# A change to a kernel

A Trainium2 kernel in raw Bass. Each change is traced through the code before it is run; then its result is given, and at the end why.

## The inputs

From the reference program:

~~~python
kernel_name = 'mk_seq_postln_d1_jaxref_r8_f2b1ae'
~~~

The reference program's inputs, by name, type and shape:

~~~text
L0_attn_hidden_states: float32 [2, 512, 512]
L0_attn_w_in: float32 [1284, 512]
L0_attn_conv_w: float32 [768, 4]
L0_attn_conv_b: float32 [768]
L0_attn_A_log: float32 [4]
L0_attn_D: float32 [4]
L0_attn_dt_bias: float32 [4]
L0_attn_w_out: float32 [512, 512]
L0_attn_ln1_w: float32 [512]
L0_attn_ln2_w: float32 [512]
L0_attn_gate_w: float32 [1792, 512]
L0_attn_up_w: float32 [1792, 512]
L0_attn_down_w: float32 [512, 1792]
L0_ffn_w_gate: float32 [1376, 512]
L0_ffn_w_up: float32 [1376, 512]
L0_ffn_w_down: float32 [512, 1376]
~~~

## The kernel

This version passes the check below. Parts that the changes do not touch are left out, as marked.

~~~python
from contextlib import ExitStack
import numpy as np
import concourse.bass as bass
from concourse import mybir
F32 = mybir.dt.float32
F32R = mybir.dt.float32r
BF16 = mybir.dt.bfloat16
ALU = mybir.AluOpType
ACT = mybir.ActivationFunctionType
P = 128
NB, L, D = 2, 512, 512
KD = D // P
NC = L // P
NT = NB * NC
H = 4
NX = 2 + H
NZ = H
TAPS = 4
FM = 1792 // P
I = 1376
FF = -(-I // P)
NIN = (NX + NZ) // 2
EPS = 1e-5
RAW = 2 * KD * P
MASKED = -3.0e38
DN_FIRST = 9
def build_schedule():
    steps, loads = [], []
    def load(kind, *which):
        loads.append((kind, *which))
        return ("load", len(loads) - 1)
    def scan_parts(b):
        parts = []
        for r in range(NC + 2):
            enter, leave = [], []
            if 2 <= r:
                enter.append(("norm2", b, r - 2))
                leave.append(("turn2", b, r - 2))
            if 1 <= r <= NC:
                enter.append(("state", b, r - 1))
            if r < NC:
                enter.append(("chunk", b, r))
                leave.append(("decay", b, r))
            if 1 <= r <= NC:
                leave.append(("outproj", b, r - 1))
            parts += [enter, leave]
        return parts
    steps += [("norm1", t) for t in range(NC)] + [("turn1", 0), ("turn1", 1), load("in", 0), ("turn1", 2),
                                                  ("turn1", 3), load("in", 1), load("in", 2)]
    later = [("norm1", t) for t in range(NC, NT)] + [("turn1", t) for t in range(NC, NT)]
    parts = scan_parts(0)
    for j in range(NX + NZ):
        steps.append(("inproj", 0, j))
        if j == 1:
            steps.append(("dt", 0))
        if j == 2:
            steps.append(("dtturn", 0))
        if j in (1, 3):
            steps.append(load("in", 3 + j // 2))
        if j >= 1 and later:
            steps.append(later.pop(0))
        if j >= NX + NZ - 2:
            steps.append(load("out", j - (NX + NZ - 2)))
        if j in (NX, NX + 1, NX + NZ - 1):
            steps += parts.pop(0)
    assert not later
    sums = [("sumgu", f) for f in range(FF)] + [("sumdn", p) for p in range(FF // 2 + 1)]
    steps.append(("dt", 1))
    for j in range(NX + NZ):
        steps.append(("inproj", 1, j))
        if j == 0:
            steps.append(("dtturn", 1))
        if j < NX + NZ - 2:
            steps.append(load(*sums.pop(0)))
        else:
            steps.append(load("gu", 0, j - (NX + NZ - 2)))
        if parts:
            steps += parts.pop(0)
    assert not parts
    parts = scan_parts(1)
    steps += parts.pop(0)
    for f in range(FM):
        steps.append(load("gu", 0, f + 2) if f + 2 < FM else load("dn", 0, f + 2 - FM))
        steps.append(("gateup", 0, f))
        if parts:
            steps += parts.pop(0)
        if sums:
            steps.append(load(*sums.pop(0)))
            if not sums:
                steps.append(("scales",))
        if f >= FM - 2:
            steps.append(("act", 0, f + 2 - FM))
    tern = [("qgu", f) for f in range(FF)] + [("qdn", p) for p in range(FF // 2 + 1)]
    for f in range(FM):
        if f % 2 == 0:
            p = f // 2 + 2
            steps.append(load("dn", 0, p) if p < FM // 2 else load("gu", 1, p - FM // 2))
        if f + 2 < FM:
            steps.append(("act", 0, f + 2))
# ... lines 100 to 143 left out
SCHEDULE, LOADS = build_schedule()
RAW_SLOTS = 3
WST_SLOTS = 3
ACT_SLOTS = 4
IN_ON_DVE = 2
INPROJ = [n for n, w in enumerate(LOADS) if w[0] == "in"]
SPLITS = [n for n, w in enumerate(LOADS) if w[0] in ("out", "gu", "dn")]
STREAMED = [n for n in SPLITS if LOADS[n][0] in ("gu", "dn")]
# ... lines 152 to 154 left out
        kind, at = s[0], s[1:]
# ... lines 156 to 163 left out
        elif kind in ("turn1", "ln1t", "scales", "dtturn"):
# ... lines 165 to 169 left out
        elif kind in ("outproj", "turn2", "ffndown"):
# ... lines 171 to 174 left out
JOB_A, JOB_B = psum_jobs()
def layer_kernel(nc, hidden, w_in, w_dt, conv_w, conv_b, a_log, d_skip, dt_bias, w_out, ln1_w, ln2_w,
                 w_gu, w_dn, f_gu, f_dn, out):
    with ExitStack() as ctx:
        def sb(name, shape, dt=F32, scope=ctx):
            return scope.enter_context(nc.sbuf_tensor(name, shape, dt))
        def sem(name):
            return ctx.enter_context(nc.semaphore(name))
        x = sb("x", [P, NT, D])
        xT_h = sb("xT_h", [P, KD, NB * L], F32R)
        xT_l = sb("xT_l", [P, KD, NB * L], F32R)
        raw = sb("raw", [P, RAW_SLOTS, RAW])
        wst = sb("wst", [P, WST_SLOTS - 1, 2, RAW], F32R)
        ident = sb("ident", [P, P])
        ones = sb("ones", [P, 1], F32R)
        nrm = sb("nrm", [P, 2, D])
        wdt_raw = sb("wdt_raw", [P, KD, H])
        dskip_sb = sb("dskip_sb", [P, H])
        alog_sb = sb("alog_sb", [P, H])
        aneg = sb("aneg", [P, H])
        dtb_sb = sb("dtb_sb", [P, H])
        convw_sb = sb("convw_sb", [P, NX, TAPS])
        convb_sb = sb("convb_sb", [P, NX])
# ... lines 198 to 238 left out
        scan = ExitStack()
# ... lines 240 to 243 left out
        decay = sb("decay", [P, H * P], F32, scan)
        ecs = sb("ecs", [P, H * P], F32, scan)
        xnbn = sb("xnbn", [P, 2 * P], F32, scan)
        xs = sb("xs", [P, H * P], F32, scan)
        state = sb("state", [P, 2, H * P], F32, scan)
        yt = sb("yt", [P, H * P], F32, scan)
        yt_h = sb("yt_h", [P, H * P], F32R, scan)
        yt_l = sb("yt_l", [P, H * P], F32R, scan)
        diag_d = sb("diag_d", [P, H * P], F32, scan)
        maskneg = sb("maskneg", [P, P], F32, scan)
        tri = sb("tri", [P, P], BF16, scan)
        strict = sb("strict", [P, P], F32R, scan)
        until_h = sb("until_h", [P, H * P], F32R, scan)
        until_l = sb("until_l", [P, H * P], F32R, scan)
        ln2_sb = sb("ln2_sb", [P, D], F32, scan)
        scan.close()
        q_gu = sb("q_gu", [P, FF, RAW], F32R)
        q_dn = sb("q_dn", [P, DN_FIRST, D], F32R)
        xbc, sz = (xbc0, xbc1), (sz0, sz1)
        psA = ctx.enter_context(nc.psum_tensor("psA", [P, 4, 512], F32))
        psB = ctx.enter_context(nc.psum_tensor("psB", [P, 4, 512], F32))
        x_loaded = [sem(f"x_loaded{t}") for t in range(NT)]
        ln1_loaded = sem("ln1_loaded")
        consts_loaded = sem("consts_loaded")
# ... lines 268 to 278 left out
        a_done = sem("a_done")
        b_done = sem("b_done")
# ... lines 281 to 289 left out
        dte_out = sem("dte_out")
        dtl_in = sem("dtl_in")
        dtl_out = sem("dtl_out")
        dt_ready = sem("dt_ready")
        conv_begun = sem("conv_begun")
        xbc_ready = sem("xbc_ready")
        decay_ready = sem("decay_ready")
        gend_ready = sem("gend_ready")
        wend_ready = sem("wend_ready")
        xs_ready = sem("xs_ready")
        cs_scaled = sem("cs_scaled")
        yth_done = sem("yth_done")
        y_ready = sem("y_ready")
# ... lines 303 to 316 left out
        def bank_a(job):
            return psA[:, JOB_A[job] % 4, :]
        def bank_b(job):
            return psB[:, JOB_B[job] % 4, :]
        def freed_a(job):
            return a_free[JOB_A[job] % 4], JOB_A[job] // 4 + 1
        def freed_b(job):
            return b_free[JOB_B[job] % 4], JOB_B[job] // 4 + 1
        def heads(tile):
            return tile.rearrange("p (h q) -> p h q", h=H)
        def chunk(c):
            return slice(c * P, (c + 1) * P)
        def load_number(*load):
            return LOADS.index(load)
        def split_count(*load):
            return SPLITS.index(load_number(*load)) + 1
        def in_split(i):
            return (in_low_ready, i + 1) if i < IN_ON_DVE else (in_low_late, i + 1 - IN_ON_DVE)
        def ternary_down(f):
            return q_dn[:, f, :] if f < DN_FIRST else q_dn_end[:, f - DN_FIRST, :]
        def streamed(*load):
            return slot_parts(STREAMED.index(load_number(*load)) % WST_SLOTS)
        def slot_parts(slot):
            tile = wst[:, slot] if slot < WST_SLOTS - 1 else wst_end[:]
            return tile[:, 0, :], tile[:, 1, :]
        def raw_arrived(eng, n):
            eng.wait_ge(raw_loaded[n % RAW_SLOTS], 16 * (n // RAW_SLOTS + 1))
        def split_parts(n):
            kind, *at = LOADS[n]
            if kind == "in":
                return win_h[:, at[0], :], win_l[:, at[0], :]
            if kind == "out":
                return wout_h[:, at[0], :], wout_l[:, at[0], :]
            return slot_parts(STREAMED.index(n) % WST_SLOTS)
        def down_used(n):
            b, f = divmod(n, FM)
            if f == FM - 1:
                return b_done, JOB_B[("down", b, NC - 1)] + 1
            return act_free, (FM - 1) * b + f + 1
        def streamed_used(i):
            kind, b, f = LOADS[STREAMED[i]]
            return (a_done, JOB_A[("u", b, f)] + 1) if kind == "gu" else down_used(FM * b + 2 * f + 1)
        TERN = [n for n, w in enumerate(LOADS) if w[0] in ("qgu", "qdn")]
        SUMS = [n for n, w in enumerate(LOADS) if w[0] in ("sumgu", "sumdn")]
        TURNS = [s for s in SCHEDULE if s[0] in ("turn1", "turn2", "ln1t")]
        NORMS = [s for s in SCHEDULE if s[0] in ("norm1", "outproj", "ln1", "ln2")]
        N_CONST = 16 * 7
        def norm_number(step):
            return NORMS.index(step)
        def tile_of(step):
            return step[1] if len(step) == 2 else NC * step[1] + step[2]
        def raw_used(n):
            if n in SPLITS:
                return low_ready, SPLITS.index(n) + 1
            if n in INPROJ:
                return in_split(INPROJ.index(n))
            if n in TERN:
                return tern_ready, TERN.index(n) + 1
            return sum_ready, sum(sum_parts(m) for m in SUMS[:SUMS.index(n) + 1])
        def sum_parts(n):
            return 2 if LOADS[n][0] == "sumgu" else down_width(LOADS[n][1]) // D
        def down_width(p):
            return RAW if 2 * p + 1 < FF else D
        block = ctx.enter_context(nc.Block())
        @block.sync
        def _(sp):
            def load_x(t):
                sp.dma_start(x[:, t, :], hidden[t]).then_inc(x_loaded[t], 16)
            sources = {"in": w_in, "out": w_out, "sumgu": f_gu, "qgu": f_gu, "sumdn": f_dn, "qdn": f_dn}
            load_x(0)
            sp.dma_start(ln1_sb[:], ln1_w.to_broadcast([P, D])).then_inc(ln1_loaded, 16)
            for t in range(1, NC):
                load_x(t)
            for n, (kind, *at) in enumerate(LOADS):
# ... lines 391 to 393 left out
                    src = sources[kind][at[0]]
                else:
                    src = (w_gu if kind == "gu" else w_dn)[at[1]]
                wide = down_width(at[0]) if kind in ("sumdn", "qdn") else RAW
                sp.dma_start(raw[:, n % RAW_SLOTS, 0:wide], src[:, 0:wide]).then_inc(raw_loaded[n % RAW_SLOTS], 16)
                if n == 1:
                    sp.dma_start(wdt_raw[:], w_dt).then_inc(consts_loaded, 16)
                    sp.dma_start(alog_sb[:], a_log.to_broadcast([P, H])).then_inc(consts_loaded, 16)
                    sp.dma_start(dtb_sb[:], dt_bias.to_broadcast([P, H])).then_inc(consts_loaded, 16)
                    sp.dma_start(dskip_sb[:], d_skip.to_broadcast([P, H])).then_inc(consts_loaded, 16)
                    sp.dma_start(convw_sb[:], conv_w).then_inc(consts_loaded, 16)
                    sp.dma_start(convb_sb[:], conv_b).then_inc(consts_loaded, 16)
                    sp.dma_start(ln2_sb[:], ln2_w.to_broadcast([P, D])).then_inc(consts_loaded, 16)
                if n == 2:
                    for t in range(NC, NT):
                        load_x(t)
            for t in range(NT):
                sp.wait_ge(out_ready, t + 1)
                sp.dma_start(out[t], x[:, t, :]).then_inc(out_stored, 16)
            sp.wait_ge(out_stored, 16 * NT)
        @block.gpsimd
        def _(pool):
            chain = [0]
            def link(ins):
                chain[0] += 1
                ins.then_inc(pool_chain, 1)
                pool.wait_ge(pool_chain, chain[0])
            def reciprocal_deviation(step, mean_square, factor):
                i = norm_number(step)
                link(nc.gpsimd.tensor_scalar(var[:, i:i + 1], mean_square, factor, EPS, ALU.mult, ALU.add))
                nc.gpsimd.tensor_tensor(rstd[:, i:i + 1], var[:, i:i + 1], minus_half[:], ALU.pow)\
                    .then_inc(rstd_ready, 1)
            nc.gpsimd.memset(minus_half[:], -0.5)
            nc.gpsimd.memset(ones[:].bitcast(F32), 1.0)
            nc.gpsimd.memset(ident[:], 0.0)
            nc.gpsimd.memset(tri[:], 1.0)
            nc.gpsimd.memset(strict[:].bitcast(F32), 1.0)
            link(nc.gpsimd.memset(maskneg[:], 0.0))
            nc.gpsimd.affine_select(out=ident[:], in_=ident[:], compare_op=ALU.not_equal, fill=1.0, base=0,
                                    pattern=[[-1, P]], channel_multiplier=1)
            nc.gpsimd.affine_select(out=tri[:], in_=tri[:], compare_op=ALU.is_ge, fill=0.0, base=0,
                                    pattern=[[1, P]], channel_multiplier=-1)
            nc.gpsimd.affine_select(out=strict[:], in_=strict[:], compare_op=ALU.is_gt, fill=0.0, base=0,
                                    pattern=[[-1, P]], channel_multiplier=1)
# ... lines 438 to 441 left out
            nc.gpsimd.sem_inc(wdt_ready, 1)
            def prepare():
                pool.wait_ge(consts_loaded, N_CONST)
                pool.wait_ge(wdt_ready, 2)
                nc.gpsimd.tensor_tensor(wdt[:, :, H:2 * H], wdt_raw[:], wdt[:, :, 0:H].bitcast(F32), ALU.subtract)\
                    .then_inc(wdt_ready, 1)
                nc.gpsimd.tensor_tensor(heads(diag_d[:]), ident[:].unsqueeze(1).to_broadcast([P, H, P]),
                                        dskip_sb[:].unsqueeze(2).to_broadcast([P, H, P]), ALU.mult)\
                    .then_inc(diag_ready, 1)
            def low_part_of_input(n):
                high, low = split_parts(n)
                pool.wait_ge(in_high_ready, INPROJ.index(n) + 1)
                raw_arrived(pool, n)
                nc.gpsimd.tensor_tensor(low, raw[:, n % RAW_SLOTS, :], high.bitcast(F32), ALU.subtract)\
                    .then_inc(in_low_late, 1)
            def up_to_query(t):
                b, c = t // NC, t % NC
                pool.wait_ge(dt_ready, b + 1)
                if t >= 1:
                    last = ((t - 1) // NC, (t - 1) % NC)
                    pool.wait_ge(b_done, JOB_B[("csb" if last[1] > 0 else "seg", *last)] + 1)
                for to, part in ((until_h, adt_h), (until_l, adt_l)):
                    nc.gpsimd.tensor_tensor(
                        heads(to[:]), tri[:].unsqueeze(1).to_broadcast([P, H, P]),
                        part[:, b, H * c:H * c + H].bitcast(F32).unsqueeze(2).to_broadcast([P, H, P]),
                        ALU.mult).then_inc(until_ready, 1)
            for step in SCHEDULE:
# ... lines 469 to 475 left out
                        pool.wait_ge(*streamed_used(STREAMED.index(n) - WST_SLOTS))
                    nc.gpsimd.tensor_tensor(low, raw[:, n % RAW_SLOTS, :], high.bitcast(F32), ALU.subtract)\
                        .then_inc(low_ready, 1)
                elif kind == "norm1":
                    pool.wait_ge(sq_ready, at[0] + 1)
                    reciprocal_deviation(step, sq[:, at[0]:at[0] + 1], 1.0 / D)
                    if at[0] == NC - 1:
                        prepare()
                elif kind == "load" and at[0] in INPROJ[IN_ON_DVE:]:
                    low_part_of_input(at[0])
                elif kind == "dtturn" and at[0] == 0:
                    up_to_query(0)
                elif kind == "decay":
                    b, c = at
                    t = NC * b + c
                    if c < NC - 1:
# ... lines 492 to 494 left out
                        if i >= 1:
                            before = (b, c - 1) if c else (b - 1, NC - 2)
                            pool.wait_ge(b_done, JOB_B[("st", *before)] + 1)
                        nc.gpsimd.tensor_tensor(heads(xs[:]), xnbn[:, 0:P].unsqueeze(1).to_broadcast([P, H, P]),
                                                wend[:, t % 2, :].unsqueeze(2).to_broadcast([P, H, P]), ALU.mult)\
                            .then_inc(xs_ready, 1)
                    if c > 0:
                        i = (NC - 1) * b + c - 1
                        pool.wait_ge(*freed_b(("csb", b, c)))
                        pool.wait_ge(xbc_ready, NX * (b + 1))
                        nc.gpsimd.tensor_tensor(heads(ecs[:]), heads(ecs[:]), xbc[b][:, 2:NX, chunk(c)], ALU.mult)\
                            .then_inc(cs_scaled, 1)
                    pool.wait_ge(*freed_b(("cb", b, c)))
                    pool.wait_ge(diag_ready, 1)
                    nc.gpsimd.tensor_tensor(decay[:], decay[:], diag_d[:], ALU.add).then_inc(att_ready, 1)
                    if t < NT - 1:
                        up_to_query(t + 1)
                elif kind == "outproj":
# ... lines 513 to 516 left out
                    pool.wait_ge(*freed_b(step))
                    nc.gpsimd.tensor_tensor(x[:, t, :], x[:, t, :], nrm[:, t % 2, :], ALU.add).then_inc(u_ready, 1)
                elif kind in ("ln1", "ln2"):
                    t = tile_of(step)
# ... lines 521 to 531 left out
        def _(s):
            def prepare():
                s.wait_ge(consts_loaded, N_CONST)
                s.wait_ge(wdt_ready, 1)
                nc.scalar.activation(wdt[:, :, 0:H], wdt_raw[:], ACT.Copy).then_inc(wdt_ready, 1)
                nc.scalar.activation(aneg[:], alog_sb[:], ACT.Exp).then_inc(aexp_ready, 1)
            def conv_silu(b, j):
                s.wait_ge(*freed_a(("in", b, j)))
                nc.scalar.activation(xbc[b][:, j, :], xbc[b][:, j, :], ACT.Silu).then_inc(xbc_ready, 1)
            sums = 0
            for step in SCHEDULE:
                kind, at = step[0], step[1:]
                if kind == "load" and at[0] in INPROJ + SPLITS:
# ... lines 545 to 549 left out
                    nc.scalar.activation(high, raw[:, n % RAW_SLOTS, :], ACT.Copy)\
                        .then_inc(in_high_ready if n in INPROJ else high_ready, 1)
                elif kind == "load" and LOADS[at[0]][0] in ("sumgu", "sumdn"):
                    n = at[0]
# ... lines 554 to 565 left out
                                             accum_out=absum[:, col:col + 1]).then_inc(sum_ready, 1)
                elif kind == "norm1":
                    t = at[0]
                    s.wait_ge(x_loaded[t], 16)
                    nc.scalar.activation(xn[:, t, :], x[:, t, :], ACT.Square, accum_out=sq[:, t:t + 1])\
                        .then_inc(sq_ready, 1)
                    if t == NC - 1:
                        prepare()
                elif kind in ("turn1", "turn2", "ln1t"):
                    t = tile_of(step)
                    s.wait_ge(b_done, JOB_B[step] + 1)
                    nc.scalar.activation(xT_h[:, :, chunk(t)], bank_b(step).rearrange("p (k q) -> p k q", k=KD),
                                         ACT.Copy).then_inc(xTh_ready, 1)
                elif kind == "dt":
# ... lines 580 to 583 left out
                elif kind == "dtturn":
                    b = at[0]
                    s.wait_ge(dte_in, b + 1)
                    nc.scalar.activation(dtw[:, 2, :], dtw[:, 1, :], ACT.Exp).then_inc(dte_out, 1)
                    s.wait_ge(dtl_in, b + 1)
                    nc.scalar.activation(dtw[:, 4, :], dtw[:, 3, :], ACT.Ln).then_inc(dtl_out, 1)
                elif kind == "inproj":
# ... lines 591 to 596 left out
                    else:
                        sem_free, _ = freed_a(job)
                        nc.scalar.activation(sz[b][:, j - NX, :], bank_a(job), ACT.Silu).then_inc(sem_free, 1)
                    if 1 <= j <= NX:
                        conv_silu(b, j - 1)
                elif kind == "chunk":
                    b, c = at
                    t = NC * b + c
                    s.wait_ge(b_done, JOB_B[("xb", b, c)] + 1)
                    if t >= 1:
                        s.wait_ge(b_done, JOB_B[("y", (t - 1) // NC, (t - 1) % NC)] + 1)
                    nc.scalar.activation(xnbn[:], bank_b(("xb", b, c))[:, 0:2 * P], ACT.Copy)\
                        .then_inc(freed_b(("xb", b, c))[0], 1)
                    s.wait_ge(*freed_b(("seg", b, c)))
                    nc.scalar.activation(decay[:], decay[:], ACT.Exp).then_inc(decay_ready, 1)
                    if c > 0:
                        job = ("csb", b, c)
                        s.wait_ge(b_done, JOB_B[job] + 1)
                        nc.scalar.activation(gend[:, t % 2, :], heads(bank_b(job))[:, :, P - 1], ACT.Exp)\
                            .then_inc(gend_ready, 1)
                        s.wait_ge(gend_ready, (NC - 1) * b + c)
                        nc.scalar.activation(ecs[:], bank_b(job), ACT.Exp).then_inc(freed_b(job)[0], 1)
                elif kind == "state":
                    t = tile_of(step)
                    s.wait_ge(*freed_b(("y", *at)))
                    if t >= 1:
                        s.wait_ge(sq_ready, NT + t)
                    nc.scalar.activation(yt_h[:], yt[:], ACT.Copy).then_inc(yth_done, 1)
                elif kind == "outproj":
                    t = tile_of(step)
                    s.wait_ge(*freed_b(step))
                    nc.scalar.activation(yt_h[:], nrm[:, t % 2, :], ACT.Square,
                                         accum_out=sq[:, NT + t:NT + t + 1]).then_inc(sq_ready, 1)
                elif kind == "gateup":
                    b, f = at
# ... lines 632 to 660 left out
        def _(v):
            chain = [0]
            def link(ins):
                chain[0] += 1
                ins.then_inc(dve_chain, 1)
                v.wait_ge(dve_chain, chain[0])
            def turned(step):
                n = TURNS.index(step)
                t = tile_of(step)
                v.wait_ge(xTh_ready, n + 1)
                nc.vector.tensor_tensor(xT_l[:, :, chunk(t)], bank_b(step).rearrange("p (k q) -> p k q", k=KD),
                                        xT_h[:, :, chunk(t)].bitcast(F32), ALU.subtract)\
                    .then_inc(freed_b(step)[0], 1)
            def statistics(t, i):
                link(nc.vector.bn_stats(bn6[:, i % 2, :], x[:, t, :]))
                nc.vector.bn_aggr(mv[:, i, :], bn6[:, i % 2, :]).then_inc(bn_ready, 1)
            for step in SCHEDULE:
# ... lines 678 to 696 left out
                elif kind == "dtturn":
                    b = at[0]
                    v.wait_ge(b_done, JOB_B[step] + 1)
                    v.wait_ge(aexp_ready, 1)
                    by_chunk = "p (c h) -> p c h"
# ... lines 702 to 706 left out
                    nc.vector.tensor_tensor(dtw[:, 0, :].rearrange(by_chunk, h=H), parts[:, :, 1, :], before_bias,
                                            ALU.add).then_inc(freed_b(step)[0], 1)
                    v.wait_ge(*freed_b(step))
                    nc.vector.scalar_tensor_tensor(out=dtw[:, 1, :], in0=dtw[:, 0, :], scalar=-1.0, in1=dtw[:, 0, :],
                                                   op0=ALU.mult, op1=ALU.min).then_inc(dte_in, 1)
                    v.wait_ge(dte_out, b + 1)
                    nc.vector.tensor_scalar(dtw[:, 3, :], dtw[:, 2, :], 1.0, None, ALU.add).then_inc(dtl_in, 1)
                    v.wait_ge(dtl_in, b + 1)
                    link(nc.vector.scalar_tensor_tensor(out=dtw[:, 5, :], in0=dtw[:, 3, :], scalar=-1.0,
# ... lines 716 to 722 left out
                    link(nc.vector.tensor_scalar(dtw[:, 6, :], dtT[:, b, :], -1.0, None, ALU.mult))
                    link(nc.vector.tensor_tensor(adt[:].rearrange(by_chunk, h=H), dtw[:, 6, :].rearrange(by_chunk, h=H),
                                                 aneg[:].unsqueeze(1).to_broadcast(chunks_heads), ALU.mult))
                    link(nc.vector.tensor_copy(adt_h[:, b, :], adt[:]))
                    nc.vector.tensor_tensor(adt_l[:, b, :], adt[:], adt_h[:, b, :].bitcast(F32), ALU.subtract)\
                        .then_inc(dt_ready, 1)
                elif kind == "inproj" and at[1] < NX:
                    b, j = at
                    job = ("in", b, j)
                    n = NX * b + j
                    v.wait_ge(conv_begun, n + 1)
                    for back in range(1, TAPS):
                        add = nc.vector.scalar_tensor_tensor(
                            out=xbc[b][:, j, back:L], in0=bank_a(job)[:, 0:L - back],
                            scalar=convw_sb[:, j, TAPS - 1 - back:TAPS - back], in1=xbc[b][:, j, back:L],
                            op0=ALU.mult, op1=ALU.add)
                        if back < TAPS - 1:
                            link(add)
                    add.then_inc(freed_a(job)[0], 1)
                elif kind == "chunk":
                    b, c = at
                    t = NC * b + c
                    job = ("seg", b, c)
                    v.wait_ge(b_done, JOB_B[job] + 1)
                    if t >= 1:
                        v.wait_ge(b_done, JOB_B[("y", (t - 1) // NC, (t - 1) % NC)] + 1)
                    nc.vector.tensor_tensor(heads(decay[:]), heads(bank_b(job)),
                                            maskneg[:].unsqueeze(1).to_broadcast([P, H, P]), ALU.add)\
                        .then_inc(freed_b(job)[0], 1)
                elif kind == "decay":
                    b, c = at
                    t = NC * b + c
                    v.wait_ge(decay_ready, t + 1)
                    if c < NC - 1:
                        i = (NC - 1) * b + c
                        if i >= 2:
                            v.wait_ge(xs_ready, i - 1)
                        nc.vector.tensor_tensor(wend[:, t % 2, :], heads(decay[:])[:, :, P - 1],
                                                dtT[:, b, H * c:H * c + H], ALU.mult).then_inc(wend_ready, 1)
                        v.wait_ge(wend_ready, i + 1)
                    job = ("cb", b, c)
                    v.wait_ge(b_done, JOB_B[job] + 1)
                    for h in range(H):
                        att = nc.vector.scalar_tensor_tensor(
# ... lines 767 to 770 left out
                elif kind == "state":
                    b, c = at
                    t = NC * b + c
                    if c < NC - 1:
                        job_s = ("st", b, c)
                        v.wait_ge(b_done, JOB_B[job_s] + 1)
                        if c == 0:
                            last = nc.vector.tensor_copy(state[:, 0, :], bank_b(job_s))
                        else:
                            v.wait_ge(gend_ready, (NC - 1) * b + c)
                            v.wait_ge(*freed_b(("st", b, c - 1)))
                            for h in range(H):
                                last = nc.vector.scalar_tensor_tensor(
                                    out=state[:, c % 2, chunk(h)], in0=state[:, (c - 1) % 2, chunk(h)],
                                    scalar=gend[:, t % 2, h:h + 1], in1=bank_b(job_s)[:, chunk(h)],
                                    op0=ALU.mult, op1=ALU.add)
                        last.then_inc(freed_b(job_s)[0], 1)
                    job = ("y", b, c)
                    v.wait_ge(b_done, JOB_B[job] + 1)
                    v.wait_ge(*freed_a(("in", b, NX + NZ - 1)))
                    if t >= 1:
                        v.wait_ge(yth_done, t)
# ... lines 793 to 796 left out
                elif kind == "outproj":
                    t = tile_of(step)
                    v.wait_ge(b_done, JOB_B[step] + 1)
                    before = ("dtturn", t) if t < 2 else ("turn2", (t - 2) // NC, (t - 2) % NC)
                    v.wait_ge(b_done, JOB_B[before] + 1)
                    nc.vector.tensor_tensor(nrm[:, t % 2, :], bank_b(step), x[:, t, :], ALU.add)\
                        .then_inc(freed_b(step)[0], 1)
# ... lines 804 to 886 left out
                elif kind == "ffndown":
                    t = tile_of(step)
                    v.wait_ge(b_done, JOB_B[step] + 1)
                    v.wait_ge(ln1_ready, t + 1)
                    nc.vector.scalar_tensor_tensor(out=x[:, t, :], in0=bank_b(step), scalar=scl[:, 13:14],
# ... lines 892 to 902 left out
        def _(pe):
            def open_a(job):
                if JOB_A[job] >= 4:
                    pe.wait_ge(a_free[JOB_A[job] % 4], JOB_A[job] // 4)
                return bank_a(job)
            def open_b(job):
                if JOB_B[job] >= 4:
                    pe.wait_ge(b_free[JOB_B[job] % 4], JOB_B[job] // 4)
                return bank_b(job)
            def split_product(ps, parts, first=True, last=True):
                for i, (sh, sl, mh, ml) in enumerate(parts):
                    nc.tensor.matmul(ps, sh, mh, start=first and i == 0, stop=False)
                    nc.tensor.matmul(ps, sh, ml, start=False, stop=False)
                    done = nc.tensor.matmul(ps, sl, mh, start=False, stop=last and i == len(parts) - 1)
                return done
            def turn(step, tile):
                ps = open_b(step)
                for k in range(KD):
                    done = nc.tensor.transpose(ps[:, chunk(k)], tile[:, chunk(k)], ident[:])
                done.then_inc(b_done, 1)
            def seq(tile, k, b):
                return tile[:, k, b * L:(b + 1) * L]
            pe.wait_ge(consts_ready, 1)
            for step in SCHEDULE:
                kind, at = step[0], step[1:]
# ... lines 928 to 930 left out
                elif kind == "turn2":
                    t = tile_of(step)
                    pe.wait_ge(nrm_ready, NT + t + 1)
                    turn(step, nrm[:, t % 2, :])
                elif kind == "ln1t":
                    pe.wait_ge(ln1_ready, at[0] + 1)
                    turn(step, x[:, at[0], :])
                elif kind == "dt":
                    b = at[0]
                    for c in range(NC):
                        pe.wait_ge(*freed_b(("turn1", NC * b + c)))
                    pe.wait_ge(wdt_ready, 3)
                    ps = open_a(("dt", b))
                    for k in range(KD):
                        nc.tensor.matmul(ps, wdt[:, k, :], seq(xT_h, k, b), start=k == 0, stop=False)
                        done = nc.tensor.matmul(ps, wdt[:, k, :], seq(xT_l, k, b), start=False, stop=k == KD - 1)
                    done.then_inc(a_done, 1)
                elif kind == "dtturn":
                    b = at[0]
                    pe.wait_ge(*freed_a(("dt", b)))
                    ps = open_b(step)
                    for c in range(NC):
                        done = nc.tensor.transpose(ps[:, 2 * H * c:2 * H * (c + 1)], nrm[0:2 * H, b, chunk(c)],
                                                   ident[0:2 * H, 0:2 * H])
                    done.then_inc(b_done, 1)
                elif kind == "inproj":
                    b, j = at
                    for c in range(NC if j == 0 else 0):
                        pe.wait_ge(*freed_b(("turn1", NC * b + c)))
                    pe.wait_ge(*in_split(j // 2))
                    ps = open_a(("in", b, j))
                    cols = [slice(2 * P * k + P * (j % 2), 2 * P * k + P * (j % 2) + P) for k in range(KD)]
                    split_product(ps, [(win_h[:, j // 2, cols[k]], win_l[:, j // 2, cols[k]], seq(xT_h, k, b),
                                        seq(xT_l, k, b)) for k in range(KD)]).then_inc(a_done, 1)
                elif kind == "chunk":
                    b, c = at
                    pe.wait_ge(xbc_ready, NX * (b + 1))
                    ps = open_b(("xb", b, c))
                    nc.tensor.transpose(ps[:, 0:P], xbc[b][:, 0, chunk(c)], ident[:])
                    nc.tensor.transpose(ps[:, P:2 * P], xbc[b][:, 1, chunk(c)], ident[:]).then_inc(b_done, 1)
                    ps = open_b(("cb", b, c))
                    nc.tensor.matmul(heads(ps), xbc[b][:, 1, chunk(c)], xbc[b][:, 2:NX, chunk(c)], start=True,
                                     stop=True).then_inc(b_done, 1)
                    pe.wait_ge(until_ready, 2 * (NC * b + c + 1))
                    ps = open_b(("seg", b, c))
                    nc.tensor.matmul(ps, strict[:], until_h[:], start=True, stop=False)
                    nc.tensor.matmul(ps, strict[:], until_l[:], start=False, stop=True).then_inc(b_done, 1)
                    if c > 0:
                        ps = open_b(("csb", b, c))
                        nc.tensor.matmul(ps, ones[:].to_broadcast([P, P]), until_h[:], start=True, stop=False)
                        nc.tensor.matmul(ps, ones[:].to_broadcast([P, P]), until_l[:], start=False, stop=True)\
                            .then_inc(b_done, 1)
                elif kind == "state":
# ... lines 984 to 986 left out
                    if c < NC - 1:
                        pe.wait_ge(xs_ready, (NC - 1) * b + c + 1)
                        ps = open_b(("st", b, c))
                        nc.tensor.matmul(ps, xnbn[:, P:2 * P], xs[:], start=True, stop=True).then_inc(b_done, 1)
                    ps = open_b(("y", b, c))
                    if c > 0:
# ... lines 993 to 998 left out
                    done = nc.tensor.matmul(ps, xnbn[:, 0:P], decay[:], start=c == 0, stop=True)
                    done.then_inc(b_done, 1)
                elif kind == "outproj":
                    t = tile_of(step)
# ... lines 1003 to 1008 left out
                elif kind == "gateup":
                    b, f = at
                    pe.wait_ge(low_ready, split_count("gu", b, f))
                    for c in range(NC):
                        pe.wait_ge(*freed_b(("turn2", b, c)))
                    high, low = streamed("gu", b, f)
                    for half, job in enumerate((("g", b, f), ("u", b, f))):
                        ps = open_a(job)
                        cols = [slice((half * KD + k) * P, (half * KD + k + 1) * P) for k in range(KD)]
                        done = split_product(ps, [(high[:, cols[k]], low[:, cols[k]], seq(xT_h, k, b), seq(xT_l, k, b)) for k in range(KD)])
                        done.then_inc(a_done, 1)
                elif kind == "down":
                    b, f = at
# ... lines 1022 to 1064 left out
def _columns(w, per):
    n_out, n_in = w.shape
    a = w.reshape(n_out // (per * P), per * P, n_in // P, P)
    return np.ascontiguousarray(a.transpose(0, 3, 2, 1)).reshape(n_out // (per * P), P, -1)
def _gate_up(gate, up):
    return np.ascontiguousarray(np.concatenate([_columns(gate, 1), _columns(up, 1)], axis=2))
def _down(w):
    n_out, n_in = w.shape
    a = w.T.reshape(n_in // (2 * P), 2, P, n_out)
    return np.ascontiguousarray(a.transpose(0, 2, 1, 3)).reshape(n_in // (2 * P), P, 2 * n_out)
def kernel(**inputs):
# ... lines 1076 to 1081 left out
    def padded(w, axis, tiles):
        pad = [(0, 0), (0, 0)]
        pad[axis] = (0, tiles * P - w.shape[axis])
        return np.pad(w, pad)
# ... lines 1086 to 1104 left out
    args = [nc.dram_tensor(f"in_{k}", v.shape, mybir.dt.from_np(v.dtype), kind="ExternalInput").ap()
            for k, v in arrays.items()]
    out = nc.dram_tensor("out", (NT, P, D), F32, kind="ExternalOutput").ap()
# ... lines 1108 to 1111 left out
~~~

## The check

Each version is built for the chip and then run in the instruction-level simulator with its race detector on. The run must end, and the outputs must be finite and agree with the reference within bounds. A version can fail by a data race, a semaphore race, a deadlock, NaN or inf, wrong values, a read of memory that it has not written, or a refusal by the build. The simulator fills memory that was never written with NaN and refuses most reads of bytes that still belong to an earlier tile.

## Change 1, to the kernel above

~~~diff
--- before.py
+++ after.py
@@ -32,64 +32,55 @@
     def scan_parts(b):
         parts = []
         for r in range(NC + 2):
-            enter, leave = [], []
-            if 2 <= r:
-                enter.append(("norm2", b, r - 2))
-                leave.append(("turn2", b, r - 2))
-            if 1 <= r <= NC:
-                enter.append(("state", b, r - 1))
-            if r < NC:
-                enter.append(("chunk", b, r))
-                leave.append(("decay", b, r))
-            if 1 <= r <= NC:
-                leave.append(("outproj", b, r - 1))
-            parts += [enter, leave]
+            state = [("state", b, r - 1)] if 1 <= r <= NC else []
+            enter = [("chunk", b, r)] if r < NC else []
+            norm = [("norm2", b, r - 2)] if r >= 2 else []
+            decay = [("decay", b, r)] if r < NC else []
+            leave = [("outproj", b, r - 1)] if 1 <= r <= NC else []
+            turn = [("turn2", b, r - 2)] if r >= 2 else []
+            parts += [([], state + enter, norm), (decay, turn + leave, [])]
         return parts
-    steps += [("norm1", t) for t in range(NC)] + [("turn1", 0), ("turn1", 1), load("in", 0), ("turn1", 2),
-                                                  ("turn1", 3), load("in", 1), load("in", 2)]
-    later = [("norm1", t) for t in range(NC, NT)] + [("turn1", t) for t in range(NC, NT)]
+    steps += [("norm1", t) for t in range(NC)]
+    steps += [("turn1", 0), ("turn1", 1), load("in", 0), ("turn1", 2), ("turn1", 3), load("in", 1)]
+    steps += [("norm1", 4), ("norm1", 5), load("in", 2), ("norm1", 6), ("norm1", 7), ("prepare",)]
     parts = scan_parts(0)
     for j in range(NX + NZ):
-        steps.append(("inproj", 0, j))
+        before, after, last = parts.pop(0) if j >= NX + NZ - 2 else ([], [], [])
+        steps += before + [("inproj", 0, j)]
+        if j == 0:
+            steps.append(load("in", 3))
         if j == 1:
             steps.append(("dt", 0))
         if j == 2:
-            steps.append(("dtturn", 0))
-        if j in (1, 3):
-            steps.append(load("in", 3 + j // 2))
-        if j >= 1 and later:
-            steps.append(later.pop(0))
-        if j >= NX + NZ - 2:
-            steps.append(load("out", j - (NX + NZ - 2)))
-        if j in (NX, NX + 1, NX + NZ - 1):
-            steps += parts.pop(0)
-    assert not later
+            steps += [load("in", 4), ("dtturn", 0)]
+        if 3 <= j < 3 + NC:
+            steps.append(("turn1", NC + j - 3))
+        if j in (5, 6):
+            steps.append(load("out", j - 5))
+        steps += after + [("conv", 0, j)] + last
     sums = [("sumgu", f) for f in range(FF)] + [("sumdn", p) for p in range(FF // 2 + 1)]
     steps.append(("dt", 1))
     for j in range(NX + NZ):
-        steps.append(("inproj", 1, j))
+        before, after, last = parts.pop(0)
+        steps += before + [("inproj", 1, j)] + after + [("conv", 1, j)] + last
         if j == 0:
             steps.append(("dtturn", 1))
-        if j < NX + NZ - 2:
+        if j % 2 == 1 and j < NX + NZ - 2:
             steps.append(load(*sums.pop(0)))
-        else:
+        if j >= NX + NZ - 2:
             steps.append(load("gu", 0, j - (NX + NZ - 2)))
-        if parts:
-            steps += parts.pop(0)
     assert not parts
     parts = scan_parts(1)
-    steps += parts.pop(0)
+    steps += sum(parts.pop(0), [])
     for f in range(FM):
+        before, after, last = parts.pop(0) if parts else ([], [], [])
         steps.append(load("gu", 0, f + 2) if f + 2 < FM else load("dn", 0, f + 2 - FM))
-        steps.append(("gateup", 0, f))
-        if parts:
-            steps += parts.pop(0)
+        steps += before + [("gateup", 0, f)] + after + last
         if sums:
             steps.append(load(*sums.pop(0)))
-            if not sums:
-                steps.append(("scales",))
         if f >= FM - 2:
             steps.append(("act", 0, f + 2 - FM))
+    steps.append(("scales",))
     tern = [("qgu", f) for f in range(FF)] + [("qdn", p) for p in range(FF // 2 + 1)]
     for f in range(FM):
         if f % 2 == 0:
@@ -185,7 +176,7 @@
         xT_l = sb("xT_l", [P, KD, NB * L], F32R)
         raw = sb("raw", [P, RAW_SLOTS, RAW])
         wst = sb("wst", [P, WST_SLOTS - 1, 2, RAW], F32R)
-        ident = sb("ident", [P, P])
+        ident = sb("ident", [P, P], F32R)
         ones = sb("ones", [P, 1], F32R)
         nrm = sb("nrm", [P, 2, D])
         wdt_raw = sb("wdt_raw", [P, KD, H])
@@ -250,7 +241,7 @@
         yt_h = sb("yt_h", [P, H * P], F32R, scan)
         yt_l = sb("yt_l", [P, H * P], F32R, scan)
         diag_d = sb("diag_d", [P, H * P], F32, scan)
-        maskneg = sb("maskneg", [P, P], F32, scan)
+        maskneg = sb("maskneg", [P, P], F32R, scan)
         tri = sb("tri", [P, P], BF16, scan)
         strict = sb("strict", [P, P], F32R, scan)
         until_h = sb("until_h", [P, H * P], F32R, scan)
@@ -293,7 +284,6 @@
         dt_ready = sem("dt_ready")
         conv_begun = sem("conv_begun")
         xbc_ready = sem("xbc_ready")
-        decay_ready = sem("decay_ready")
         gend_ready = sem("gend_ready")
         wend_ready = sem("wend_ready")
         xs_ready = sem("xs_ready")
@@ -397,6 +387,9 @@
                 wide = down_width(at[0]) if kind in ("sumdn", "qdn") else RAW
                 sp.dma_start(raw[:, n % RAW_SLOTS, 0:wide], src[:, 0:wide]).then_inc(raw_loaded[n % RAW_SLOTS], 16)
                 if n == 1:
+                    for t in range(NC, NT):
+                        load_x(t)
+                if n == 2:
                     sp.dma_start(wdt_raw[:], w_dt).then_inc(consts_loaded, 16)
                     sp.dma_start(alog_sb[:], a_log.to_broadcast([P, H])).then_inc(consts_loaded, 16)
                     sp.dma_start(dtb_sb[:], dt_bias.to_broadcast([P, H])).then_inc(consts_loaded, 16)
@@ -404,9 +397,6 @@
                     sp.dma_start(convw_sb[:], conv_w).then_inc(consts_loaded, 16)
                     sp.dma_start(convb_sb[:], conv_b).then_inc(consts_loaded, 16)
                     sp.dma_start(ln2_sb[:], ln2_w.to_broadcast([P, D])).then_inc(consts_loaded, 16)
-                if n == 2:
-                    for t in range(NC, NT):
-                        load_x(t)
             for t in range(NT):
                 sp.wait_ge(out_ready, t + 1)
                 sp.dma_start(out[t], x[:, t, :]).then_inc(out_stored, 16)
@@ -425,10 +415,10 @@
                     .then_inc(rstd_ready, 1)
             nc.gpsimd.memset(minus_half[:], -0.5)
             nc.gpsimd.memset(ones[:].bitcast(F32), 1.0)
-            nc.gpsimd.memset(ident[:], 0.0)
+            nc.gpsimd.memset(ident[:].bitcast(F32), 0.0)
             nc.gpsimd.memset(tri[:], 1.0)
             nc.gpsimd.memset(strict[:].bitcast(F32), 1.0)
-            link(nc.gpsimd.memset(maskneg[:], 0.0))
+            link(nc.gpsimd.memset(maskneg[:].bitcast(F32), 0.0))
             nc.gpsimd.affine_select(out=ident[:], in_=ident[:], compare_op=ALU.not_equal, fill=1.0, base=0,
                                     pattern=[[-1, P]], channel_multiplier=1)
             nc.gpsimd.affine_select(out=tri[:], in_=tri[:], compare_op=ALU.is_ge, fill=0.0, base=0,
@@ -445,7 +435,7 @@
                 pool.wait_ge(wdt_ready, 2)
                 nc.gpsimd.tensor_tensor(wdt[:, :, H:2 * H], wdt_raw[:], wdt[:, :, 0:H].bitcast(F32), ALU.subtract)\
                     .then_inc(wdt_ready, 1)
-                nc.gpsimd.tensor_tensor(heads(diag_d[:]), ident[:].unsqueeze(1).to_broadcast([P, H, P]),
+                nc.gpsimd.tensor_tensor(heads(diag_d[:]), ident[:].bitcast(F32).unsqueeze(1).to_broadcast([P, H, P]),
                                         dskip_sb[:].unsqueeze(2).to_broadcast([P, H, P]), ALU.mult)\
                     .then_inc(diag_ready, 1)
             def low_part_of_input(n):
@@ -479,8 +469,8 @@
                 elif kind == "norm1":
                     pool.wait_ge(sq_ready, at[0] + 1)
                     reciprocal_deviation(step, sq[:, at[0]:at[0] + 1], 1.0 / D)
-                    if at[0] == NC - 1:
-                        prepare()
+                elif kind == "prepare":
+                    prepare()
                 elif kind == "load" and at[0] in INPROJ[IN_ON_DVE:]:
                     low_part_of_input(at[0])
                 elif kind == "dtturn" and at[0] == 0:
@@ -569,8 +559,8 @@
                     s.wait_ge(x_loaded[t], 16)
                     nc.scalar.activation(xn[:, t, :], x[:, t, :], ACT.Square, accum_out=sq[:, t:t + 1])\
                         .then_inc(sq_ready, 1)
-                    if t == NC - 1:
-                        prepare()
+                elif kind == "prepare":
+                    prepare()
                 elif kind in ("turn1", "turn2", "ln1t"):
                     t = tile_of(step)
                     s.wait_ge(b_done, JOB_B[step] + 1)
@@ -607,8 +597,9 @@
                         s.wait_ge(b_done, JOB_B[("y", (t - 1) // NC, (t - 1) % NC)] + 1)
                     nc.scalar.activation(xnbn[:], bank_b(("xb", b, c))[:, 0:2 * P], ACT.Copy)\
                         .then_inc(freed_b(("xb", b, c))[0], 1)
-                    s.wait_ge(*freed_b(("seg", b, c)))
-                    nc.scalar.activation(decay[:], decay[:], ACT.Exp).then_inc(decay_ready, 1)
+                    s.wait_ge(b_done, JOB_B[("seg", b, c)] + 1)
+                    nc.scalar.activation(decay[:], bank_b(("seg", b, c)), ACT.Exp)\
+                        .then_inc(freed_b(("seg", b, c))[0], 1)
                     if c > 0:
                         job = ("csb", b, c)
                         s.wait_ge(b_done, JOB_B[job] + 1)
@@ -726,7 +717,7 @@
                     link(nc.vector.tensor_copy(adt_h[:, b, :], adt[:]))
                     nc.vector.tensor_tensor(adt_l[:, b, :], adt[:], adt_h[:, b, :].bitcast(F32), ALU.subtract)\
                         .then_inc(dt_ready, 1)
-                elif kind == "inproj" and at[1] < NX:
+                elif kind == "conv" and at[1] < NX:
                     b, j = at
                     job = ("in", b, j)
                     n = NX * b + j
@@ -739,20 +730,10 @@
                         if back < TAPS - 1:
                             link(add)
                     add.then_inc(freed_a(job)[0], 1)
-                elif kind == "chunk":
-                    b, c = at
-                    t = NC * b + c
-                    job = ("seg", b, c)
-                    v.wait_ge(b_done, JOB_B[job] + 1)
-                    if t >= 1:
-                        v.wait_ge(b_done, JOB_B[("y", (t - 1) // NC, (t - 1) % NC)] + 1)
-                    nc.vector.tensor_tensor(heads(decay[:]), heads(bank_b(job)),
-                                            maskneg[:].unsqueeze(1).to_broadcast([P, H, P]), ALU.add)\
-                        .then_inc(freed_b(job)[0], 1)
                 elif kind == "decay":
                     b, c = at
                     t = NC * b + c
-                    v.wait_ge(decay_ready, t + 1)
+                    v.wait_ge(*freed_b(("seg", b, c)))
                     if c < NC - 1:
                         i = (NC - 1) * b + c
                         if i >= 2:
@@ -918,7 +899,7 @@
             def turn(step, tile):
                 ps = open_b(step)
                 for k in range(KD):
-                    done = nc.tensor.transpose(ps[:, chunk(k)], tile[:, chunk(k)], ident[:])
+                    done = nc.tensor.transpose(ps[:, chunk(k)], tile[:, chunk(k)], ident[:].bitcast(F32))
                 done.then_inc(b_done, 1)
             def seq(tile, k, b):
                 return tile[:, k, b * L:(b + 1) * L]
@@ -951,7 +932,7 @@
                     ps = open_b(step)
                     for c in range(NC):
                         done = nc.tensor.transpose(ps[:, 2 * H * c:2 * H * (c + 1)], nrm[0:2 * H, b, chunk(c)],
-                                                   ident[0:2 * H, 0:2 * H])
+                                                   ident[0:2 * H, 0:2 * H].bitcast(F32))
                     done.then_inc(b_done, 1)
                 elif kind == "inproj":
                     b, j = at
@@ -966,15 +947,17 @@
                     b, c = at
                     pe.wait_ge(xbc_ready, NX * (b + 1))
                     ps = open_b(("xb", b, c))
-                    nc.tensor.transpose(ps[:, 0:P], xbc[b][:, 0, chunk(c)], ident[:])
-                    nc.tensor.transpose(ps[:, P:2 * P], xbc[b][:, 1, chunk(c)], ident[:]).then_inc(b_done, 1)
+                    nc.tensor.transpose(ps[:, 0:P], xbc[b][:, 0, chunk(c)], ident[:].bitcast(F32))
+                    nc.tensor.transpose(ps[:, P:2 * P], xbc[b][:, 1, chunk(c)], ident[:].bitcast(F32)).then_inc(b_done, 1)
                     ps = open_b(("cb", b, c))
                     nc.tensor.matmul(heads(ps), xbc[b][:, 1, chunk(c)], xbc[b][:, 2:NX, chunk(c)], start=True,
                                      stop=True).then_inc(b_done, 1)
                     pe.wait_ge(until_ready, 2 * (NC * b + c + 1))
                     ps = open_b(("seg", b, c))
                     nc.tensor.matmul(ps, strict[:], until_h[:], start=True, stop=False)
-                    nc.tensor.matmul(ps, strict[:], until_l[:], start=False, stop=True).then_inc(b_done, 1)
+                    nc.tensor.matmul(ps, strict[:], until_l[:], start=False, stop=False)
+                    nc.tensor.matmul(heads(ps), ident[:], maskneg[:].unsqueeze(1).to_broadcast([P, H, P]), start=False,
+                                     stop=True).then_inc(b_done, 1)
                     if c > 0:
                         ps = open_b(("csb", b, c))
                         nc.tensor.matmul(ps, ones[:].to_broadcast([P, P]), until_h[:], start=True, stop=False)
~~~

### Trace

1. Hunks in order.
 - `build_schedule`: `scan_parts` yields triples. norm2 follows conv, turn2 precedes outproj, and there are new `prepare` and `conv` steps. `in`, `out` and `sum` loads move, and `scales` goes after the FM loop.
 - `ident` and `maskneg` become F32R. Memsets, `diag_d` and transposes bitcast them to F32.
 - `decay_ready` is dropped.
 - SP issues x tiles 4..7 at n==1 and constants at n==2.
 - `prepare` on Pool and ScalarE gets its own step.
 - ScalarE takes Exp straight from the seg bank into `decay` and frees the bank.
 - VectorE loses its `chunk` block, conv runs on the `conv` step, and decay waits `freed_b(seg)`.
 - PE adds a third seg matmul with `ident` and `maskneg`.

2. Part counts. NC=4, NX=6, NZ=4, so the inproj loops run j=0..9 and `scan_parts` gives 2*6=12 triples. Loop 0 pops at j=8,9 (2) and loop 1 pops 10, so `assert not parts` holds. Batch 1 takes one through `sum(parts.pop(0), [])`, legal because the triple holds lists, then 11 at f=0..10. Sums: FF=11 gives 11+6=17; j=1,3,5,7 take 4, and f=0..12 take 13. `scales` then follows the last sum.

3. Triples for batch 0: 0 chunk0; 1 decay0; 2 state0, chunk1; 3 decay1, outproj0; 4 state1, chunk2, then norm2(0); 5 decay2, turn2(0), outproj1; 10 norm2(3); 11 turn2(3). Every state(c) follows decay(c), and every turn2 follows its norm2. gateup(0,0) comes after turn2(0,3) at j=9 of loop 1.

4. Is everything chunk(0,0) needs earlier? It sits after inproj(0,8). `pe.wait_ge(xbc_ready, NX * (b + 1))` wants 6. ScalarE issues `conv_silu(0,5)` at inproj j=6, after VectorE's conv(0,5). dtturn(0) is at j=2. Available.

5. Does moving conv make a cycle? ScalarE at inproj(b,j) issues conv j's begin, then silu j-1, which waits VectorE conv(b,j-1), an earlier step. VectorE conv(b,j) waits `conv_begun` from ScalarE's inproj(b,j), ahead of that step's state and chunk. In loop 1, j=3, VectorE handles decay2 work and then turn2, and ScalarE, which has no decay work, reaches turn2 in the same schedule order. At j=5 of loop 0, turn1(6) needs xTh from ScalarE, whose own prerequisite is conv(0,4). All edges point backwards. PE bank A: in0, in1, dt0, in2 fill four banks, and in3 waits conv(0,0), also earlier.

6. Bank B around chunk: cb is freed only at `decay`. chunk(0,1) opens xb, cb, seg, csb as k..k+3, and dtturn(1), at the end of j=0, is k+4. It needs xb's bank, which ScalarE's chunk frees. The next use of cb's bank is after decay1. For state then chunk, st,y,xb,cb,seg,csb is k..k+5; seg waits st's free and csb waits y's free, both from VectorE's state step. No cycle.

7. Prepare: SP loads n=0,1,2 need no slot, so the constants at n==2 are issued freely. The seven increments make N_CONST=112. ScalarE waits `wdt_ready` 1 (Pool's early inc), Pool waits 2, PE dt waits 3. x tiles 4..7 are issued at n==1, before norm1(4). The tuple `("prepare",)` has no `at[0]`, and the printed tests look at kind first.

8. `decay` without its VectorE writer. ScalarE waits y(t-1) in the same step, then `b_done` of seg, then writes. For t=4 it waits y(0,3). VectorE's wend read of t-1 precedes y(t-1) through its own `wend_ready` wait, then the cb free that Pool waits, then Pool's `att_ready` increment. PE's wait on that lies in left-out lines, but that edge is unchanged. The new reader wait `freed_b(("seg", b, c))` is met only by ScalarE's Exp on that bank, since the next job there opens only after that increment. One increment per job remains.

9. Did another VectorE write lean on the removed wait for y(t-1)? `state[:, c % 2]` overwrites what y(c-1) read, and VectorE's preceding state step waited `b_done` of y(c-1). wend is covered by `xs_ready` i-1, and at t=4, whose slot was last read at t=2, by VectorE's wait for `b_done` of st(0,2). `att` overwrites decay after freed seg. None is exposed.

10. New matmul: `ident.T @ maskneg` gives out[m, h, q] = maskneg[m, q], the same orientation as the old broadcast add. Both operands are F32R, [P,P] stationary and 4*128=512 moving columns, one bank. `start=False` follows until_h's `start=True` over the same 512 columns, so the bits are set and it adds, as the Trainium skill's PSUM page states for `first_mm`. MASKED -3.0e38 times 1 stays below fp32's maximum after a mantissa rounding, and zero times a finite number is zero, so no NaN. Exp then gives 0 as before.

11. Who writes `maskneg` before PE reads? Pool memset, then a select in left-out lines 438-441, then PE's `consts_ready`. The old VectorE reader waited for seg's `b_done`, a PE-derived order; PE's own wait on `consts_ready` comes before all its steps. The F32R select form is printed for `strict`, and bitcast memset for `ones`.

12. `ident` users: turn, dtturn, xb transposes and `diag_d` all bitcast to F32, matching F32 data and products. Sizes are unchanged at 4 bytes, so no space moves.

13. `nrm`: outproj(t) writes slot t%2 after turn2(t-2), one round earlier; outproj t=0,1 wait dtturn 0,1. dt(1) uses slot 1 before outproj(0,1) at j=3 of loop 1. norm2(r-2) and outproj(r-1) touch different slots.

14. Earlier `out` loads: formerly after turn1(7), now out0 is at j=5 before turn1(7) at j=6. Would wout share bytes with `xn`? Allocations 198 to 243 are left out, so this stays open. Likewise the later sums' scratch output (554 to 565) runs to f=12; the last sum still precedes act(0,0). `xT_h` chunks 0..3 are overwritten only after PE's turn2, later than all inproj(0,*).

15. Weighing: no printed line yields a fault. The riskiest new access is ScalarE's Exp write of `decay`, closed by its waits on y(t-1) and on seg's `b_done`. The residual risk is storage sharing in unseen lines with `out` and `sum` loads moved, which would show as a data race. The forecast is a pass.

Verdict before the run: it passes the check (chance of passing: 80 in 100).

### Result

The version passed the check.

## Why change 1 passed

A near version failed with a data race:

~~~text
RaceCondition: Single-core race (core 0)
READ(convb_sb) without proper synchronization with prior op WRITE(convb_sb) that updates consts_loaded to 96, but this READ only waited on consts_loaded >= 0. The prior op is SDMA packets on HWDGE queue of SP (qSPDynamicHW) engines 0,1,2,3,4,5,6,7,8,9,10,11,12,13,14,15 (#17 on engine 0).
Prior Instruction I-69 :  SP DMACopy out=[dt.float32@convb_sb_set:[[6, 128], [1, 6]]] in=[dt.float32@in_conv_b_set:[[6, 128], [1, 6]]] queue=qSPDynamicHW mode=Copy oob_is_err=True cce_op=AluOpType.bypass single_packet=False ant_dge_precooked=True  update:S[consts_loaded]+=16
[cut]
~~~

From that version to this one:

~~~diff
--- before.py
+++ after.py
@@ -43,5 +43,5 @@
     steps += [("norm1", t) for t in range(NC)]
     steps += [("turn1", 0), ("turn1", 1), load("in", 0), ("turn1", 2), ("turn1", 3), load("in", 1)]
-    steps += [("norm1", 4), ("norm1", 5), load("in", 2)]
+    steps += [("norm1", 4), ("norm1", 5), load("in", 2), ("norm1", 6), ("norm1", 7), ("prepare",)]
     parts = scan_parts(0)
     for j in range(NX + NZ):
@@ -49,5 +49,5 @@
         steps += before + [("inproj", 0, j)]
         if j == 0:
-            steps += [("norm1", 6), ("norm1", 7), ("prepare",), load("in", 3)]
+            steps.append(load("in", 3))
         if j == 1:
             steps.append(("dt", 0))
~~~

The easiest place to break is the moved constants wait. `convb_sb` is filled by the sixth of seven constant DMAs, now issued at `n == 2`. The printed wait of ScalarE and Pool for them is in `prepare()`, `wait_ge(consts_loaded, N_CONST)` with 16 * 7 = 112. The change takes it out of `norm1` and gives it a schedule step of its own.

This version puts `("prepare",)` before the loop that appends `("inproj", 0, 0)`. ScalarE therefore passes the wait before its first inproj work. VectorE's reads of `convw_sb` follow through `v.wait_ge(conv_begun, n + 1)`, likely raised by that ScalarE work.

The near version appended `("prepare",)` at `if j == 0:`, after `("inproj", 0, j)`. Its message reports a READ of `convb_sb` that had waited only for `consts_loaded >= 0`, against the write that brings the semaphore to 96, which is 6 * 16. The reader is cut from the message. It is likely ScalarE's first convolution step of inproj(0,0), whose lines are left out.

The deciding rule comes from the message and the code: a reader's engine must be synchronized with the DMA before it reads, here by a wait for the DMA's count, directly or through another engine. The DMA page agrees that only the full count shows the data landed. In the starting kernel, `if t == NC - 1: prepare()` inside `norm1` gave that order.

On a chip. No chip run of this version is shown, and a pass in the simulator leaves that open.

The trace in hindsight. The forecast was right. Step 7 came nearest: it counted `N_CONST=112`, the DMA issue at n==2 and the `wdt_ready` chain, but it never asked who reads `convb_sb` or `convw_sb`, or whether `prepare` precedes inproj(0,0). That order is the one the near version broke. Step 10 closed the mask product and step 8 the `decay` write soundly. Step 14 rested on left-out allocations and left open whether the moved `out` and `sum` loads share storage with live data; the pass settles that doubt for the simulator. Steps 8 and 11 also leaned in part on left-out lines, for PE's wait and the select that fills `maskneg`.

To carry over. When a change moves a step that holds an engine's only wait for constant loads, list every constant under that semaphore and check that each engine's first reader comes after the wait in the new schedule.
